# A change to a kernel

A Trainium2 kernel in raw Bass. Each change is traced through the code before it is run; then its result is given, and at the end why.

## The inputs

From the reference program:

~~~python
kernel_name = 'mk_xattn_ffn_d2_seqx_r4_b95a49'
~~~

The reference program's inputs, by name, type and shape:

~~~text
x: float32 [4, 512, 512]
ctx_512: float32 [4, 512, 128]
mask_SxS2_bk1: bool [512, 512]
mask_BxS2_bf0: bool [4, 512]
L0_xattn_Wq: float32 [128, 128]
L0_xattn_bq: float32 [128]
L0_xattn_Wk: float32 [128, 128]
L0_xattn_bk: float32 [128]
L0_ffn_w_gate: float32 [1408, 512]
L0_ffn_w_up: float32 [1408, 512]
L0_ffn_w_down: float32 [512, 1408]
L0_ffn_up_reorder_index: int32 [512]
L0_ffn_down_reorder_index: int32 [1408]
L1_xattn_Wq: float32 [2048, 512]
L1_xattn_w_kc_q: float32 [16, 128, 384]
L1_xattn_w_kc_kv: float32 [16, 128, 128]
L1_xattn_W_qr: float32 [16, 384, 64]
L1_xattn_W_kr: float32 [16, 128, 64]
L1_xattn_Wo: float32 [512, 2048]
L1_ffn_Wr: float32 [32, 512]
L1_ffn_U: float32 [32, 512, 16]
L1_ffn_V: float32 [32, 16, 512]
L1_ffn_attr: float32 [32, 32]
L1_ffn_Wa: float32 [1, 32]
~~~

## The kernel

This version passes the check below. Parts that the changes do not touch are left out, as marked.

~~~python
from contextlib import ExitStack
import numpy as np
import concourse.bass as bass
from concourse import mybir
P = 128
B, S, D = 4, 512, 512
T = B * S
NT = T // P
TPB = S // P
KC = D // P
DC = 128
FF = 1408
FC = FF // P
H = 16
# ... lines 15 to 31 left out
AX_X = mybir.AxisListType.X
# ... lines 33 to 35 left out
def ring(ctx, nc):
    def sb(name, shape, dt=F32):
        return ctx.enter_context(nc.sbuf_tensor(name, shape, dt))
    def ps(name, shape, dt=F32):
        return ctx.enter_context(nc.psum_tensor(name, shape, dt))
    def sem(name):
        return ctx.enter_context(nc.semaphore(name))
# ... lines 43 to 56 left out
def stage_masked_attention(nc, sem, clear_stale, d, x_res, mean, rstd, ident, tok, w_in):
    with ExitStack() as ctx:
        sb, ps, _ = ring(ctx, nc)
# ... lines 60 to 71 left out
        qT = sb("a_qT", [P, S])
# ... lines 73 to 86 left out
        x_loaded = [sem(f"a_x_loaded{b}") for b in range(B)]
# ... lines 88 to 226 left out
        def _(dve):
            def statistics(b):
                first = (2 * TPB + 2) * b
                dve.wait_ge(x_loaded[b], 16)
                for n in range(TPB * b, TPB * (b + 1)):
                    dve.bn_stats(stats[:, n, :], x_res[:, n, :]).then_inc(stats_done, 1)
                dve.wait_ge(stats_done, first + TPB)
                for n in range(TPB * b, TPB * (b + 1)):
                    dve.bn_aggr(mv[:, n, :], stats[:, n, :]).then_inc(stats_done, 1)
                dve.wait_ge(stats_done, first + 2 * TPB)
                tiles = slice(TPB * b, TPB * (b + 1))
                dve.tensor_scalar(var_eps[:, tiles], mv[:, tiles, 1], LN_EPS, None, ALU.add).then_inc(stats_done, 1)
                dve.tensor_scalar(neg_mean[:, tiles], mv[:, tiles, 0], -1.0, None, ALU.mult).then_inc(stats_done, 1)
            def update(n, s):
# ... lines 241 to 243 left out
                dve.scalar_tensor_tensor(x_res[:, n, :], prob[:, s, :], rinv[:, s:s + 1], x_res[:, n, :],
                                         ALU.mult, ALU.add, accum_out=tok["sum"][:, n:n + 1]).then_inc(x_done, 1)
            def tile(n, t, b):
# ... lines 247 to 250 left out
                dve.scalar_tensor_tensor(z[:, s, :], ps_s[:, s, :], -SCALE, xn[:, s, :], ALU.mult, ALU.mult).then_inc(z_scaled, 1)
                dve.wait_ge(z_scaled, n + 1)
                dve.wait_ge(bias_mm, n + 1)
                dve.tensor_tensor_reduce(z[:, s, :], z[:, s, :], ps_bias[:, s, :], 1.0, 3.0e38, ALU.add, ALU.min, nmax[:, s:s + 1]).then_inc(max_done, 1)
                if n:
                    update(n - 1, 1 - s)
            for b in range(B):
                statistics(b)
# ... lines 259 to 262 left out
SQUARE_LAG = 5
ROUNDER = 2.0 ** 20
# ... lines 265 to 271 stand in the diff
        raw, raw_d, gathered, down_loaded = w_in["raw"], w_in["raw_d"], w_in["gathered"], w_in["down_loaded"]
        top = sb("w_top", [P, N + KC])
        scale = sb("w_scale", [P, N + KC])
# ... lines 275 to 280 left out
        neg_mean, tok_sq = tok["neg_mean"], tok["sq"]
# ... lines 282 to 287 left out
        ps_t = ps("w_pst", [P, SLOTS, 1024], BF16)
        mid_weights = sb("w_midweights", [P, 2, MID_WIDTH])
        out_weights = sb("w_outweights", [P, 2, HEAD_WIDTH - MID_WIDTH])
# ... lines 291 to 299 stand in the diff
        halves = sem("w_halves")
# ... lines 301 to 316 left out
        kept = sem("w_kept")
# ... lines 318 to 321 left out
        mid_done = sem("w_mid_done")
# ... lines 323 to 328 left out
        b_lo = sem("w_b_lo")
        b_stored = [sem(f"w_b_stored{s}") for s in range(2)]
        PIECES = ((0, 4), (4, 8), (8, FC))
        DOWN = N + NT
        ALL = DOWN + KC * len(PIECES)
        LAG = 2
        TOPS = ((0, 2), (2, 7), (7, 14), (14, N))
# ... lines 336 to 476 left out
        def _(pe):
# ... lines 478 to 484 left out
            def head_out(k):
                pe.wait_ge(out_loaded[k % 2], 16 * (k // 2 + 1))
                after(pe, b_lo, k - 1)
                pe.matmul(ps_b[:, k % 2, :], out_weights[:, k % 2, :DC], out_weights[:, k % 2, DC:], start=True, stop=True).then_inc(b_mm, 1)
            def head_queries(k):
                pe.wait_ge(wq_loaded[k % 2], 16 * (k // 2 + 1))
                pe.wait_ge(mid_done, k + 1)
# ... lines 492 to 496 left out
            def heads(o):
                if (k := head_at(o)) is not None:
                    head_mid(k)
                if (k := head_at(o - 1)) is not None:
# ... lines 501 to 509 stand in the diff
                    pe.wait_ge(scales, 3 * len(TOPS) + 1)
                    pe.transpose(ps_st, scale[:], identf[:])
                for k in range(blocks(o)):
                    ins = pe.transpose(ps_t[:, o % SLOTS, k * P:(k + 1) * P], q[:, o % SLOTS, k * P:(k + 1) * P], ident_b[:])
                ins.then_inc(turned, 1)
        @block.vector
        def _(dve):
            def make_scales(rows, g):
                dve.wait_ge(maxima, g + 1)
                dve.tensor_scalar(scale[:, rows], top[:, rows], 1.0 / FP8_MAX, None, ALU.mult).then_inc(scales, 1)
                dve.wait_ge(scales, 3 * g + 1)
                dve.reciprocal(inv[:, 0, rows], scale[:, rows]).then_inc(scales, 1)
                dve.wait_ge(scales, 3 * g + 2)
                dve.tensor_scalar(inv[:, 1, rows], inv[:, 0, rows], ROUNDER, None, ALU.mult).then_inc(scales, 1)
            def weight_tops(g):
                first, last = TOPS[g]
                dve.tensor_reduce(top[:, first:last], raw[:, first:last, :], AX_X, ALU.max, apply_absolute_value=True).then_inc(maxima, 1)
# ... lines 527 to 570 left out
            for o in range(ALL + 3):
# ... lines 572 to 586 left out
                if o < ALL:
                    shift_item(o)
                if 0 < o <= ALL:
                    round_item(o - 1)
# ... lines 591 to 597 stand in the diff
        up = sb("g_up", [P, 2, FF])
        big = sb("g_big", [P, 2, FF], BF16)
        hq = sb("g_hq", [P, 2, FF], BF16)
        hqT = sb("g_hqT", [P, 2, FC, P], BF16)
        htop = sb("g_htop", [P, 3, 5])
# ... lines 603 to 609 stand in the diff
        gate_mm = sem("g_gate_mm")
        up_mm = sem("g_up_mm")
        gate_out = sem("g_gate_out")
# ... lines 613 to 629 left out
        x_done = sem("g_x_done")
# ... lines 631 to 638 left out
        block = ctx.enter_context(nc.Block())
        @block.sync
        def _(sp):
            load_next(sp)
            x_rows = x_out.rearrange("(n p) c -> p n c", p=P)
            for b in range(B - 1):
                sp.wait_ge(x_done, TPB * (b + 1))
                sp.dma_start(x_rows[:, TPB * b:TPB * (b + 1), :], x_res[:, TPB * b:TPB * (b + 1), :]).then_inc(x_stored, 16)
# ... lines 647 to 656 stand in the diff
            pool.memset(htop_steps[:, 1:2], 1.0 / FP8_MAX / ROUNDER).then_inc(steps_made, 1)
            def step(n):
                if runs(n - 1):
# ... lines 660 to 664 left out
                    pool.tensor_tensor(gate[:, m % 3, :], gate[:, m % 3, :], up[:, m % 2, :], ALU.mult).then_inc(prod_done, 1)
                if runs(n - 4):
                    m = n - 4
                    pool.wait_ge(y_out, m + 1)
                    pool.tensor_tensor(y[:, m % 2, :], y[:, m % 2, :], scale_rows[:, 2 * FF:2 * FF + D], ALU.mult).then_inc(y_weighed, 1)
                    pool.wait_ge(y_weighed, m + 1)
                    pool.tensor_tensor(x_res[:, m, :], x_res[:, m, :], y[:, m % 2, :], ALU.add).then_inc(x_done, 1)
# ... lines 672 to 677 stand in the diff
                    m = n - 2
                    act.wait_ge(inverted, m + 1)
                    after(act, hrounded, m - 1)
                    act.activation(big[:, m % 2, :], gate[:, m % 3, :], ACT.Abs, scale=htop[:, m % 3, 4:5]).then_inc(hbig, 1)
                    act.activation(gate[:, m % 3, :], gate[:, m % 3, :], ACT.Copy, scale=htop[:, m % 3, 3:4]).then_inc(hscaled, 1)
                    act.activation(y_scale[:, m:m + 1], htop[:, m % 3, 1:2], ACT.Copy, scale=out_scale[:, m:m + 1]).then_inc(y_scaled, 1)
# ... lines 684 to 689 left out
                if runs(n - 4):
# ... lines 691 to 694 left out
                    act.activation(y[:, m % 2, :], ps_y[:], ACT.Copy, scale=y_scale[:, m:m + 1]).then_inc(y_out, 1)
# ... lines 696 to 700 left out
                if runs(n - 1):
                    m = n - 1
                    act.wait_ge(htops, m + 1)
                    act.activation(htop[:, m % 3, 1:3], htop_steps[:], ACT.Copy, scale=htop[:, m % 3, 0:1]).then_inc(steps_scaled, 1)
# ... lines 705 to 708 left out
        def _(pe):
            def hidden(n, base, bank, free, done):
                after(pe, free, n)
                for j, (a, b) in enumerate(CH):
                    for c in range(KC):
                        ins = pe.matmul(bank[:, j, :b - a], qT[:, n, c, :], w_guT[:, c, base + a:base + b], start=(c == 0), stop=(c == KC - 1))
                ins.then_inc(done, 1)
            def turn_hidden(n, g):
                a, b = TURNS[g]
                if g == 0:
                    pe.wait_ge(hrounded, n + 1)
                after(pe, hqT_done, 2 * n + g)
# ... lines 721 to 727 stand in the diff
                    turn_hidden(n - 3, 0)
                if runs(n + 1):
                    hidden(n + 1, 0, ps_g, gate_out, gate_mm)
                if runs(n - 3):
                    turn_hidden(n - 3, 1)
                if runs(n + 1):
                    hidden(n + 1, FF, ps_u, up_out, up_mm)
# ... lines 735 to 788 left out
E = 32
RE = 16
TOP = 2
def expert_buffers(sb, sem):
    return {
        "xT_or_u": sb("l_xT_or_e_uw", [P, KC, 2, S], F32R),
        "kst_or_v": sb("l_kst_or_e_vw", [P, 2, 2, 2, S], F32R),
        "raw_r": sb("e_rawr", [P, KC, E]),
        "r_w": sb("e_rw", [P, KC, 4, E], F32R),
        "x_first": sb("l_xraw_or_e_xfirst", [P, TPB, D]),
# ... lines 799 to 804 stand in the diff
        "rstd": sb("e_rstd", [P, 2, 2]),
# ... lines 806 to 813 left out
        "x_loaded": sem("e_first_x_loaded"),
        "u_hi": sem("e_u_hi"),
        "u_lo": sem("e_u_lo"),
# ... lines 817 to 834 left out
def expert_statistics(dve, e_in, q, tiles):
    s, first, done = q % 2, 5 * q, e_in["stats_done"]
    for t in range(2):
        dve.bn_stats(e_in["stats"][:, s, t, :], tiles[t]).then_inc(done, 1)
    for t in range(2):
        dve.wait_ge(done, first + t + 1)
        dve.bn_aggr(e_in["mv"][:, s, t, :], e_in["stats"][:, s, t, :]).then_inc(done, 1)
    dve.wait_ge(done, first + 4)
    dve.tensor_scalar(e_in["var_eps"][:, s, :], e_in["mv"][:, s, :, 1], LN_EPS, None, ALU.add).then_inc(done, 1)
def expert_power(pool, e_in, q):
    pool.wait_ge(e_in["stats_done"], 5 * (q + 1))
    pool.tensor_tensor(e_in["rstd"][:, q % 2, :], e_in["var_eps"][:, q % 2, :], e_in["half"][:], ALU.pow).then_inc(e_in["rstd_done"], 1)
def latent_buffers(sb, sem, acc):
    kv_rows = sb("l_kvrows", [P, KC, E * RE])
    tables = sb("l_tables", [P, KC, D])
    return {
        "kv_rows": kv_rows[:].rearrange("p c n -> p (c n)").rearrange("p (n c) -> p n c", c=DC),
        "cos": tables[:, 0, :].rearrange("p (n c) -> p n c", c=DC),
        "sin": tables[:, 1, :].rearrange("p (n c) -> p n c", c=DC),
# ... lines 854 to 859 stand in the diff
        "kr_loaded": sem("l_kr_loaded"),
        "a_loaded": sem("l_a_loaded"),
        "x_loaded": sem("l_first_x_loaded"),
        "x_stored": sem("l_x2_stored"),
    }
def load_latent(sp, d, scr, l_in):
    sp.dma_start(l_in["kv_rows"][:], d["ctx"].rearrange("(n p) c -> p n c", p=P)).then_inc(l_in["rows_loaded"], 16)
    sp.dma_start(l_in["cos"][:], d["rope_cos"].rearrange("(n p) c -> p n c", p=P)).then_inc(l_in["rows_loaded"], 16)
    sp.dma_start(l_in["sin"][:], d["rope_sin"].rearrange("(n p) c -> p n c", p=P)).then_inc(l_in["rows_loaded"], 16)
    sp.dma_start(l_in["kr_raw"][:], d["kr_pairs"].rearrange("h p n -> p h n")).then_inc(l_in["kr_loaded"], 16)
    for h in range(2):
        sp.dma_start(l_in["a_w"][:, h].rearrange("p a c n -> p (a c n)").bitcast(F32), scr["a"][h]).then_inc(l_in["a_loaded"], 16)
def stage_latent_attention(nc, sem, clear_stale, d, scr, x_out, ident, l_in, e_in):
    UNITS, HEADS, ITERS = 32, 8, B * H // 8
    TURN_LAG, PV_LAG, OUT_LAG = 2, 6, 23
    QUAD = 4
    with ExitStack() as ctx:
        sb, ps, _ = ring(ctx, nc)
        out_w = sb("l_outw", [P, 2, QUAD, 2, D], F32R)
        a_w, acc, kv_rows, kr_raw = l_in["a_w"], l_in["acc"], l_in["kv_rows"], l_in["kr_raw"]
# ... lines 880 to 902 left out
        mv = sb("l_mv", [P, 2])
# ... lines 904 to 909 stand in the diff
        ps_s = ps("l_pss", [P, 2, S])
        ps_p = ps("l_psp", [P, 2, S])
        ps_qk = ps("l_psqk", [P, S])
        ps_c = ps("l_psc", [P, 2, S])
        ps_o = ps("l_pso", [P, D])
# ... lines 915 to 920 left out
        x_loaded = [sem(f"l_x_loaded{s}") for s in range(2)]
# ... lines 922 to 928 left out
        x_stored = sem("l_x_stored")
# ... lines 930 to 944 left out
        first_turned = sem("l_first_turned")
        first_hi = sem("l_first_hi")
# ... lines 947 to 1027 left out
        def _(sp):
# ... lines 1029 to 1044 left out
            def load_tokens(b):
                for c in range(KC):
                    sp.dma_start(flat(xT[:, c]), one(scr["xT"], b)[:, c * 2 * S:(c + 1) * 2 * S]).then_inc(xT_loaded[c], 16)
            xT_tiles = scr["xT"].rearrange("b p (c a t n) -> b t p c a n", c=KC, a=2, t=TPB)
            def load_next(b, t):
                if not isinstance(b, int) or b or t >= 2:
                    sp.wait_ge(x_normed, TPB * b + t - 1)
                sp.dma_start(x_raw[:, t % 2, :], one(x2, b + 1)[t]).then_inc(x_loaded[t % 2], 16)
            def store_next(b, t):
                sp.wait_ge(x_lo, TPB * b + t + 1)
                sp.dma_start(one(xT_tiles, b + 1)[t].rearrange("p c a n -> p (c a) n"), xT_next[:].rearrange("p c a n -> p (c a) n").bitcast(F32)).then_inc(x_stored, 16)
            def load_keys(b):
                sp.dma_start(flat(kvT), one(scr["kvT"], b)).then_inc(kvT_loaded, 16)
            x2 = scr["x2"].rearrange("(b t p) c -> b t p c", b=B, p=P)
# ... lines 1059 to 1064 stand in the diff
            for c in range(TPB):
                sp.sem_inc(kv_loaded[c], 16)
                sp.sem_inc(acc_loaded[c], 16)
            for c in range(KC):
                sp.sem_inc(xT_loaded[c], 16)
            move_keys(0, 0)
            sp.wait_ge(kr_lo, 2)
            sp.dma_start(scr["kr"].rearrange("h p n -> p h n"), kr_parts.rearrange("p h a n -> p h (a n)").bitcast(F32)).then_inc(kr_stored, 16)
            for b in range(1, B):
                sp.wait_ge(rows_lo, b + 1)
                sp.dma_start(scr["kv"][b], flat(cT[:, b - 1])).then_inc(rows_stored, 16)
                sp.wait_ge(cols_lo, b + 1)
                sp.dma_start(scr["kvT"][b], flat(cT[:, 2 + b])).then_inc(cols_stored, 16)
            sp.wait_ge(kr_stored, 16)
            def batch(b, first=False, last=False):
                for p in range(HP):
# ... lines 1081 to 1104 left out
                    if p == HP - 1 and not last:
                        sp.wait_ge(x_stored, 16 * TPB * (b + 1))
                        load_tokens(b + 1)
                    if not first and p == 1:
                        for c in range(TPB):
                            sp.wait_ge(pv_mm, TPB * H * b - (TPB - 1 - c))
# ... lines 1111 to 1116 left out
            def swap(b, t):
                sp.wait_ge(added, (4 * b - 1) * TPB + t + 1)
                sp.dma_start(one(x3, b - 1)[t], acc[:, t, :]).then_inc(acc_stored[t], 16)
                sp.wait_ge(acc_stored[t], 16 * b)
                sp.dma_start(acc[:, t, :], one(x2, b)[t]).then_inc(acc_loaded[t], 16)
            def load_experts():
                sp.dma_start(l_in["raw_u"][:], d["U"].rearrange("(c p) n -> p c n", p=P)).then_inc(e_in["w_loaded"], 16)
# ... lines 1124 to 1134 stand in the diff
            def unit(n, j):
                if j < UNITS:
                    pool.wait_ge(rinv_done, UNITS * n + j + 1)
                    pool.tensor_tensor(prob[:, j % 4, :], prob[:, j % 4, :], rinv[:, j % 4:j % 4 + 1].broadcast_to([P, S]), ALU.mult).then_inc(normed, 1)
                if in_tail(n, j):
                    if j == UNITS + 5:
# ... lines 1141 to 1152 left out
            pool.wait_ge(l_in["rows_loaded"], 48)
# ... lines 1154 to 1289 left out
        def _(act):
# ... lines 1291 to 1339 left out
            def expert_weights(j):
                if (c := expert_chunk(j, UNITS + 1)) is not None:
                    act.wait_ge(e_in["w_loaded"], 48)
                    act.wait_ge(q_mm, NP_)
                    act.activation(u_w[:, c, 0, :], l_in["raw_u"][:, c, :], ACT.Copy).then_inc(e_in["u_hi"], 1)
                if (c := expert_chunk(j, UNITS + 10)) is not None:
                    act.wait_ge(s_mm, UNITS * ITERS)
                    act.activation(v_w[:, c, 0, :], l_in["raw_v"][:, c, :], ACT.Copy).then_inc(e_in["v_hi"], 1)
                    if c == 0:
                        for part in (0, 2):
# ... lines 1350 to 1355 stand in the diff
                    act.activation(e_xT[:, 0, :, 0, t * P:(t + 1) * P], ps_s[:, t, :].rearrange("p (c n) -> p c n", n=P), ACT.Copy).then_inc(e_in["xT_hi"], 1)
            def split_rows(b):
                act.wait_ge(rope_done, 4 * b + 4)
                act.activation(rows_parts(b, 0), kv_rows[:, TPB * b:TPB * (b + 1), :], ACT.Copy).then_inc(rows_hi, 1)
# ... lines 1360 to 1368 stand in the diff
            split_cols(0)
# ... lines 1370 to 1374 left out
            for b in range(2, B):
# ... lines 1376 to 1379 left out
        def _(dve):
# ... lines 1381 to 1396 left out
            def unit(n, j):
# ... lines 1398 to 1407 left out
                if j % 4 == 3 and (at := out_step(n, j - 1)) is not None:
# ... lines 1409 to 1411 left out
                    dve.wait_ge(acc_loaded[t], 16 * (q_index // (H // QUAD) + 1))
                    dve.wait_ge(added, TPB * q_index + t) if not isinstance(n, int) or n or quad or t else None
                    dve.tensor_tensor(acc[:, t, :], out_bank(n, quad, t)[:], acc[:, t, :], ALU.add).then_inc(added, 1)
                if j < UNITS:
                    invert(n, j)
                if j % 4 == 2 and (at := lagged(n, j, PV_LAG + 4)) is not None:
# ... lines 1418 to 1421 left out
                if (np := next_pair(n, j)) is not None:
# ... lines 1423 to 1428 stand in the diff
                    dve.bn_stats(stats[:], x_raw[:, j // 8, :]).then_inc(x_stats, 1)
# ... lines 1430 to 1432 left out
                    dve.tensor_scalar(var_eps[:], mv[:, 1:2], LN_EPS, None, ALU.add).then_inc(x_stats, 1)
# ... lines 1434 to 1436 left out
                if i == 3:
                    dve.wait_ge(rstd_done, k + 1)
                    after(dve, x_turned, k)
                    dve.tensor_scalar(xn[:], x_raw[:, j // 8, :], mv[:, 0:1], x_rstd[:], ALU.subtract, ALU.mult).then_inc(x_normed, 1)
            def expert_weights(j):
                if (c := expert_chunk(j, UNITS + 1)) is not None:
                    dve.wait_ge(e_in["u_hi"], c + 1)
                    dve.tensor_tensor(u_w[:, c, 1, :], l_in["raw_u"][:, c, :], u_w[:, c, 0, :].bitcast(F32), ALU.subtract).then_inc(e_in["u_lo"], 1)
                if (c := expert_chunk(j, UNITS + 10)) is not None:
                    dve.wait_ge(e_in["v_hi"], c + 1)
                    dve.tensor_tensor(v_w[:, c, 1, :], l_in["raw_v"][:, c, :], v_w[:, c, 0, :].bitcast(F32), ALU.subtract).then_inc(e_in["v_lo"], 1)
# ... lines 1448 to 1453 stand in the diff
                    expert_statistics(dve, e_in, 0, [x_raw[:, t, :] for t in range(2)])
                if (t := j - (UNITS + 9)) in (0, 1):
                    dve.wait_ge(e_in["rstd_done"], 1)
                    dve.wait_ge(turned, UNITS * ITERS)
                    dve.tensor_scalar(e_xn[:, t, :], x_raw[:, t, :], e_in["mv"][:, 0, t, 0:1], e_in["rstd"][:, 0, t:t + 1], ALU.subtract, ALU.mult).then_inc(e_in["normed"], 1)
                if (t := j - (UNITS + 17)) in (0, 1):
# ... lines 1460 to 1464 left out
            def split_rows(b):
                dve.wait_ge(rows_hi, b + 1)
                dve.tensor_tensor(rows_parts(b, 1), kv_rows[:, TPB * b:TPB * (b + 1), :], rows_parts(b, 0).bitcast(F32), ALU.subtract).then_inc(rows_lo, 1)
# ... lines 1468 to 1470 left out
            dve.sem_inc(out_mm, TPB)
            dve.wait_ge(l_in["x_loaded"], 16)
# ... lines 1473 to 1496 left out
            for b in range(2, B):
# ... lines 1498 to 1500 left out
def stage_routed_experts(nc, sem, clear_stale, d, x_in, out, ident, acc, e_in):
    PAIRS = NT // 2
    with ExitStack() as ctx:
        sb, ps, _ = ring(ctx, nc)
# ... lines 1505 to 1513 stand in the diff
        sc = sb("e_sc", [P, 2, 2, E])
# ... lines 1515 to 1518 left out
        ex = sb("e_ex", [P, 2, 2, E])
        g = sb("e_g", [P, 2, 4, 2, E])
# ... lines 1521 to 1524 left out
        ps_x = ps("e_psx", [P, D])
        ps_t = ps("e_pst", [P, 2, D])
# ... lines 1527 to 1537 stand in the diff
        xT_hi = e_in["xT_hi"]
        xT_lo = e_in["xT_lo"]
# ... lines 1540 to 1554 left out
        def tile_x(n):
            if n < TPB:
                return e_in["x_first"][:, n, :]
            return x_mid[:, n - TPB, :] if n < NT - TPB else acc[:, n - (NT - TPB), :]
        def rows_of(q):
            return (2 * q, 2 * q + 1) if 0 <= q < PAIRS else ()
        scores = ps_r[:2 * E, :2 * P]
        def turned_scores(t):
            return ps_r[:, 2 * P + 2 * E * t:2 * P + 2 * E * (t + 1)]
        block = ctx.enter_context(nc.Block())
        @block.sync
# ... lines 1566 to 1573 stand in the diff
                sp.wait_ge(res_done, n + 1)
                sp.dma_start(out_rows[n], res[:, n % 2, :]).then_inc(stored[n % 2], 16)
            for s in range(2):
                sp.wait_ge(stored[s], 16 * (NT // 2))
            clear_stale(sp)
        @block.gpsimd
        def _(pool):
            pool.iota(order[:], pattern=[[1, E]], base=0, channel_multiplier=0, allow_small_or_imprecise_dtypes=True).then_inc(setup, 1)
            for q in range(2, PAIRS):
                expert_power(pool, e_in, q)
        @block.scalar
        def _(act):
# ... lines 1586 to 1594 left out
            for q in range(PAIRS + 1):
                s = q % 2
                for n in rows_of(q - 1):
                    keep_hT(n)
                if q < PAIRS:
# ... lines 1600 to 1608 stand in the diff
                    act.wait_ge(route, ROUTE_STEPS * q + 2)
                    for t in range(2):
                        act.activation(ex[:, s, t, :], sc[:, s, t, :], ACT.Exp, bias=nbest[:, s, t:t + 1], accum_out=total[:, s, t:t + 1]).then_inc(exp_done, 1)
                if q + 1 < PAIRS:
                    keep_xT(2 * q + 3)
        @block.tensor
        def _(pe):
# ... lines 1616 to 1630 left out
            def turn_scores(q):
                pe.wait_ge(route_kept, q + 1)
# ... lines 1633 to 1643 stand in the diff
            def turn_hidden(n):
                pe.wait_ge(hid_done, n + 1)
                after(pe, hT_lo, n - 1)
                for c in range(KC):
                    ins = pe.transpose(ps_t[:, n % 2, c * P:(c + 1) * P], hid[:, n % 2, c * P:(c + 1) * P], ident[:])
# ... lines 1649 to 1656 left out
            pe.wait_ge(e_in["u_lo"], KC)
            pe.wait_ge(e_in["r_hi"], 3)
# ... lines 1659 to 1678 stand in the diff
                    values(n)
                for n in rows_of(q):
                    turn_hidden(n)
        @block.vector
        def _(dve):
            def statistics(q):
                if 2 * q < NT - TPB and 2 * q % TPB == 0:
                    dve.wait_ge(x_loaded[2 * q // TPB - 1], 16)
                expert_statistics(dve, e_in, q, [tile_x(n) for n in rows_of(q)])
            def normalize(n):
# ... lines 1689 to 1691 left out
                dve.tensor_scalar(xn[:, t, :], tile_x(n), mv[:, s, t, 0:1], rstd[:, s, t:t + 1], ALU.subtract, ALU.mult).then_inc(normed, 1)
# ... lines 1693 to 1696 left out
                                  xT[:, s, :, 0, cols].bitcast(F32), ALU.subtract).then_inc(xT_lo, 1)
            def split_hT(n):
# ... lines 1699 to 1715 stand in the diff
                return a.rearrange("p (t o) -> p t o", o=1).broadcast_to([P, 2, E])
            def choose(q):
                s, base = q % 2, ROUTE_STEPS * q
                dve.wait_ge(route_turned, q + 1)
                dve.tensor_reduce(sc[:, s], ps_r[:, 2 * P:2 * P + 4 * E].rearrange("p (t a e) -> p t e a", t=2, a=2), AX_X, ALU.add).then_inc(route, 1)
                dve.wait_ge(route, base + 1)
                dve.tensor_reduce(nbest[:, s, :], sc[:, s], AX_X, ALU.max, negate=True).then_inc(route, 1)
# ... lines 1723 to 1751 left out
            def gate(q):
                s, base = q % 2, ROUTE_STEPS * q
                dve.tensor_tensor(g[:, s, 2], g[:, s, 1], wide(aw[:, 3, :]), ALU.mult).then_inc(route, 1)
                dve.wait_ge(route, base + 18)
                dve.tensor_reduce(small[:, s, 4, :], g[:, s, 2], AX_X, ALU.add).then_inc(route, 1)
                dve.wait_ge(route, base + 19)
                dve.tensor_scalar(y_gate[:, 2 * q:2 * q + 2], small[:, s, 4, :], 0.2, 0.9, ALU.mult, ALU.add).then_inc(route, 1)
            def weigh_hidden(n):
                dve.wait_ge(hid_mm, n + 1)
                after(dve, hid_turned, n - 1)
                dve.tensor_tensor(hid[:, n % 2, :].rearrange("p (e r) -> p e r", r=RE), ps_h[:, n % 2, :].rearrange("p (e r) -> p e r", r=RE),
                                  g[:, n // 2 % 2, 1, n % 2, :].rearrange("p (e o) -> p e o", o=1).broadcast_to([P, E, RE]), ALU.mult).then_inc(hid_done, 1)
            def output(n):
# ... lines 1765 to 1767 left out
                dve.scalar_tensor_tensor(res[:, n % 2, :], ps_v[:, n % 2, :], y_gate[:, n:n + 1], tile_x(n), ALU.mult, ALU.add).then_inc(res_done, 1)
            for q in range(PAIRS + 1):
                before, ahead = rows_of(q - 1), rows_of(q + 1)
                for t in range(2):
                    if before:
# ... lines 1773 to 1781 stand in the diff
                        dve.wait_ge(setup, 1)
                    choose(q)
                if ahead:
                    split_xT(ahead[0])
                if q < PAIRS:
                    weigh(q)
                    for n in rows_of(q):
                        weigh_hidden(n)
# ... lines 1790 to 1798 stand in the diff
    step = np.float32(1.0) / np.float32(10000.0) ** (np.arange(0, DC, 2, dtype=np.float32) / np.float32(DC))
    angle = np.arange(S, dtype=np.float32)[:, None] * step[None, :]
# ... lines 1801 to 1812 left out
class Stages:
# ... lines 1814 to 1816 left out
    def sem(self, name):
        self.shared.append(self.lasting.enter_context(self.nc.semaphore(name)))
        return self.shared[-1]
    def run(self, build, *args):
        before, stale = self.held, self.used
        self.held, self.used = ExitStack(), []
        def sem(name):
            self.used.append(self.held.enter_context(self.nc.semaphore(name)))
            return self.used[-1]
        build(self.nc, sem, lambda sp: clear(sp, stale), *args)
        before.close()
# ... lines 1828 to 1834 left out
def program(nc, d, out):
    stages = Stages(nc)
    with ExitStack() as ctx:
        sb, _, _ = ring(ctx, nc)
        ident = sb("ident", [P, P])
        scr = {
# ... lines 1841 to 1849 left out
        with ExitStack() as late:
            with ExitStack() as first:
                def far(name, shape, dt=F32):
                    return first.enter_context(nc.sbuf_tensor(name, shape, dt, side="right"))
                tok = {"sum": far("tok_sum", [P, NT]), "neg_mean": far("tok_negmean", [P, NT]), "sq": far("tok_sq", [P, NT])}
                x_res = far("x_res", [P, NT, D])
                mean = far("mean", [P, NT])
                rstd = far("rstd", [P, NT])
                with ExitStack() as loads:
# ... lines 1859 to 1877 stand in the diff
            stages.run(stage_latent_attention, d, scr, scr["x3"], ident, l_in, e_in)
        stages.run(stage_routed_experts, d, scr["x3"], out, ident, acc, e_in)
    stages.end()
def head_weights(inputs):
    def rows_by_chunks(a):
        return a.reshape(H, QC, P, -1).transpose(0, 2, 1, 3).reshape(H, P, -1)
# ... lines 1884 to 1933 left out
~~~

## The check

Each version is built for the chip and then run in the instruction-level simulator with its race detector on. The run must end, and the outputs must be finite and agree with the reference within bounds. A version can fail by a data race, a semaphore race, a deadlock, NaN or inf, wrong values, a read of memory that it has not written, or a refusal by the build. The simulator fills memory that was never written with NaN and refuses most reads of bytes that still belong to an earlier tile.

## Change 1, to the kernel above

~~~diff
--- before.py
+++ after.py
@@ -265,7 +265,7 @@
 SUBNORMAL_ROUNDER = 1.5 * 2.0 ** 14
 SLOTS = 4
 SCALES_SLOT = (2 * FC + 9) % SLOTS
-def stage_quantize(nc, sem, clear_stale, d, scr, x_res, rstd, tok, w_guT, w_dT, scale_rows, ident_b, qT, out_scale, w_in):
+def stage_quantize(nc, sem, clear_stale, d, scr, x_res, rstd, tok, w_guT, w_dT, scale_rows, ident_b, qT, out_scale, w_in, ps_first):
     N = 2 * FC
     with ExitStack() as ctx:
         sb, ps, _ = ring(ctx, nc)
@@ -291,9 +291,9 @@
         mid = sb("w_mid", [P, 2, R])
         a_parts = sb("w_aparts", [P, 2, KC, 2, R], F32R)
         b_parts = sb("w_bparts", [P, 2, 2, D], F32R)
-        ps_m = ps("w_psm", [P, 512])
+        ps_m = ps_first[:, 0, :]
         ps_a = ps("w_psa", [P, KC, 2, R])
-        ps_b = ps("w_psb", [P, 2, D])
+        ps_b = ps_first[:, 1:, :]
         ps_st = ps_t[:N + KC, SCALES_SLOT, :].bitcast(F32)[:, 2 * P:3 * P]
         scale_dram = nc.dram_tensor("w_scale_rows", [N + KC, P], F32).ap()
         ids = sem("w_ids")
@@ -501,9 +501,20 @@
                     head_out(k)
                 if (k := head_at(o - 3)) is not None:
                     head_queries(k)
+            def first_gate(j):
+                if j == 0:
+                    pe.wait_ge(kept, DOWN)
+                    pe.wait_ge(mid_done, H)
+                else:
+                    pe.wait_ge(b_lo, H - 2 + j)
+                a, b = ((0, 512), (512, 1024), (1024, FF))[j]
+                for c in range(KC):
+                    pe.matmul(ps_first[:, j, :b - a], qT[:, 0, c, :], w_guT[:, c, a:b], start=(c == 0), stop=(c == KC - 1))
             pe.wait_ge(ids, 4)
             for o in range(ALL):
                 heads(o)
+                if o >= ALL - 4 and o < ALL - 1:
+                    first_gate(o - (ALL - 4))
                 pe.wait_ge(rounded, o + 1)
                 reuse(pe, kept, o)
                 if o == SCALES_AT:
@@ -591,7 +602,7 @@
                 heads(o)
             dve.wait_ge(tok_scales, 4)
             dve.wait_ge(rounded, ALL)
-def stage_quantized_gated(nc, sem, clear_stale, d, x_res, w_guT, w_dT, scale_rows, ident_b, qT, out_scale, x_out, x_stored, load_next, hand_over):
+def stage_quantized_gated(nc, sem, clear_stale, d, x_res, w_guT, w_dT, scale_rows, ident_b, qT, out_scale, x_out, x_stored, load_next, hand_over, ps_g):
     with ExitStack() as ctx:
         sb, ps, _ = ring(ctx, nc)
         gate = sb("g_gate", [P, 3, FF])
@@ -603,7 +614,7 @@
         htop_steps = sb("g_htopsteps", [P, 2])
         y_scale = sb("g_yscale", [P, NT])
         y = sb("g_y", [P, 2, D])
-        ps_g = ps("g_psg", [P, 3, 512])
+        warm = sb("g_warm", [P, NT])
         ps_u = ps("g_psu", [P, 3, 512])
         ps_t = ps("g_pst", [P, 1024], BF16)
         ps_y = ps("g_psy", [P, D])
@@ -647,10 +658,10 @@
                 if b == 0:
                     hand_over(sp)
             clear_stale(sp)
+            sp.wait_ge(x_stored, 16 * (B - 1))
             for n in range(NT - TPB, NT):
                 sp.wait_ge(x_done, n + 1)
                 sp.dma_start(x_rows[:, n, :], x_res[:, n, :]).then_inc(x_stored, 16)
-            sp.wait_ge(x_stored, 16 * (B - 1 + TPB))
         @block.gpsimd
         def _(pool):
             pool.memset(htop_steps[:, 0:1], 1.0 / FP8_MAX).then_inc(steps_made, 1)
@@ -672,6 +683,7 @@
             steps(step)
         @block.scalar
         def _(act):
+            act.activation(warm[:], out_scale[:], ACT.Silu)
             act.wait_ge(steps_made, 2)
             def step(n):
                 if runs(n - 2):
@@ -721,7 +733,7 @@
                 for c in range(a, b):
                     ins = pe.transpose(ps_t[:, (c - a) * P:(c - a + 1) * P], hq[:, n % 2, c * P:(c + 1) * P], ident_b[:])
                 ins.then_inc(hturned, 1)
-            hidden(0, 0, ps_g, gate_out, gate_mm)
+            pe.sem_inc(gate_mm, 1)
             hidden(0, FF, ps_u, up_out, up_mm)
             def step(n):
                 if runs(n - 3):
@@ -799,6 +811,10 @@
         "pT_or_work": sb("l_pT_or_e_work", [P, 2, 2, TPB, S], F32R),
         "prob_or_rows": sb("l_prob_or_e_rows", [P, 4, S]),
         "half": sb("e_half", [P, 2]),
+        "aw": sb("e_aw", [P, 4, E]),
+        "aw_loaded": sem("e_aw_loaded"),
+        "aw_done": sem("e_aw_done"),
+        "aw_exp": sem("e_aw_exp"),
         "stats": sb("e_stats", [P, 2, 2, 6]),
         "mv": sb("e_mv", [P, 2, 2, 2]),
         "var_eps": sb("e_vareps", [P, 2, 2]),
@@ -854,6 +870,8 @@
         "kr_raw": tables[:, 2:].rearrange("p c n -> p (c n)").rearrange("p (h n) -> p h n", n=P),
         "raw_u": kv_rows,
         "raw_v": tables,
+        "attr": kv_rows[:, :2, :].rearrange("p c n -> p (c n)").rearrange("p (e a) -> p e a", e=E),
+        "wa": kv_rows[:, 2, :32],
         "a_w": sb("l_aw", [P, 2, 2, KC, P], F32R),
         "acc": acc,
         "rows_loaded": sem("l_rows_loaded"),
@@ -904,6 +922,7 @@
         var_eps = sb("l_vareps", [P, 1])
         m_half = sb("l_mhalf", [P, 1])
         x_rstd = sb("l_xrstd", [P, 1])
+        warm = sb("l_warm", [P, 1])
         nmax = sb("l_nmax", [P, 4])
         rsum = sb("l_rsum", [P, 4])
         rinv = sb("l_rinv", [P, 4])
@@ -1059,6 +1078,7 @@
             x3 = x_out.rearrange("(b t p) c -> b t p c", b=B, p=P)
             for t in range(2):
                 load_next(0, t)
+            sp.wait_ge(l_in["x_stored"], 16 * (B - 1 + TPB))
             sp.sem_inc(kvT_loaded, 16)
             for s in range(2):
                 sp.sem_inc(w_loaded[s], 32)
@@ -1124,11 +1144,16 @@
                 sp.dma_start(l_in["raw_v"][:], d["V"].rearrange("(c p) n -> p c n", p=P)).then_inc(e_in["w_loaded"], 16)
                 sp.dma_start(e_in["raw_r"][:], d["WrT"].rearrange("(c p) n -> p c n", p=P)).then_inc(e_in["w_loaded"], 16)
                 sp.dma_start(e_in["x_first"][:], x_out.rearrange("(n p) c -> p n c", p=P)[:, :TPB, :]).then_inc(e_in["x_loaded"], 16)
+            def load_gates():
+                sp.wait_ge(e_in["u_lo"], KC)
+                sp.dma_start(l_in["attr"], d["attr"].rearrange("(o e) a -> o e a", o=1).broadcast_to([P, E, 32])).then_inc(e_in["aw_loaded"], 16)
+                sp.dma_start(l_in["wa"], d["Wa"].broadcast_to([P, 32])).then_inc(e_in["aw_loaded"], 16)
             batch(0, first=True)
             with sp.Fori(1, B - 1) as b:
                 batch(b)
             batch(B - 1, last=True)
             load_out(3, TPB * (4 * B - 1))
+            load_gates()
             clear_stale(sp)
         @block.gpsimd
         def _(pool):
@@ -1350,6 +1375,9 @@
                             act.activation(r_w[:, :, part, :], e_in["raw_r"][:], ACT.Copy).then_inc(e_in["r_hi"], 1)
                         act.activation(r_w[:, :, 3, :], e_in["raw_r"][:], ACT.Copy, scale=0.0).then_inc(e_in["r_hi"], 1)
             def expert_tokens(j):
+                if j == UNITS + 15:
+                    act.wait_ge(e_in["aw_done"], 2)
+                    act.activation(e_in["aw"][:, 1, :], e_in["aw"][:, 0, :], ACT.Exp, scale=-1.0).then_inc(e_in["aw_exp"], 1)
                 if (t := j - (UNITS + 16)) in (0, 1):
                     act.wait_ge(e_in["x_turned"], t + 1)
                     act.wait_ge(pv_mm, TPB * H * B)
@@ -1360,9 +1388,11 @@
             def split_cols(b):
                 act.wait_ge(rows_turned, b + 1)
                 act.activation(cols_parts(b, 0), ps_c[:, b % 2, :], ACT.Copy).then_inc(cols_hi, 1)
+            act.activation(warm[:], ident[:, :1], ACT.Exp)
             act.wait_ge(l_in["kr_loaded"], 16)
             act.activation(kr_w[:, :, 0, :], kr_raw[:, :2, :], ACT.Copy).then_inc(kr_hi, 1)
             act.activation(kr_parts[:, :, 0, :], kr_raw[:], ACT.Copy).then_inc(kr_hi, 1)
+            act.wait_ge(l_in["x_stored"], 16 * (B - 1 + TPB))
             for t in range(TPB):
                 act.wait_ge(first_turned, t + 1)
                 act.activation(xT[:, :, 0, t * P:(t + 1) * P], first_banks[t].rearrange("p (c n) -> p c n", n=P), ACT.Copy).then_inc(first_hi, 1)
@@ -1423,6 +1453,7 @@
                     prepare(np[0], np[1], j % 8)
                 if in_tail(n, j):
                     expert_weights(j)
+                    expert_gates(j)
                     expert_tokens(j)
                 if i == 1:
                     dve.wait_ge(x_loaded[j // 8], 16 * (n + 1))
@@ -1448,6 +1479,19 @@
                     if c == 0:
                         dve.wait_ge(e_in["r_hi"], 1)
                         dve.tensor_tensor(r_w[:, :, 1, :], e_in["raw_r"][:], r_w[:, :, 0, :].bitcast(F32), ALU.subtract).then_inc(e_in["r_lo"], 1)
+            def expert_gates(j):
+                aw, aw_done = e_in["aw"], e_in["aw_done"]
+                if j == UNITS + 14:
+                    dve.wait_ge(e_in["aw_loaded"], 32)
+                    dve.tensor_tensor(l_in["attr"], l_in["attr"], l_in["wa"].rearrange("p (o a) -> p o a", o=1).broadcast_to([P, E, 32]), ALU.mult).then_inc(aw_done, 1)
+                    dve.wait_ge(aw_done, 1)
+                    dve.tensor_reduce(aw[:, 0, :], l_in["attr"], AX_X, ALU.add).then_inc(aw_done, 1)
+                if j == UNITS + 19:
+                    dve.wait_ge(e_in["aw_exp"], 1)
+                    dve.tensor_scalar(aw[:, 2, :], aw[:, 1, :], 1.0, None, ALU.add).then_inc(aw_done, 1)
+                    dve.wait_ge(aw_done, 3)
+                    dve.reciprocal(aw[:, 3, :], aw[:, 2, :]).then_inc(aw_done, 1)
+                    dve.wait_ge(aw_done, 4)
             def expert_tokens(j):
                 if j == UNITS + 5:
                     dve.wait_ge(e_in["x_loaded"], 16)
@@ -1505,9 +1549,7 @@
         work = expert_views(e_in)
         u_w, v_w, r_w, xT, hT, xn, hid = (work[name] for name in ("u_w", "v_w", "r_w", "xT", "hT", "xn", "hid"))
         mv, rstd = e_in["mv"], e_in["rstd"]
-        attr = sb("e_attr", [P, E, 32])
-        wa = sb("e_wa", [P, 32])
-        aw = sb("e_aw", [P, 4, E])
+        aw = e_in["aw"]
         order = sb("e_order", [P, E])
         x_mid = sb("e_x", [P, NT - 2 * TPB, D])
         scT = sb("e_scT", [2 * E, 2 * P])
@@ -1527,11 +1569,8 @@
         ps_r = ps("e_psr", [P, 512])
         ps_h = ps("e_psh", [P, 2, E * RE])
         ps_v = ps("e_psv", [P, 2, D])
-        a_loaded = sem("e_a_loaded")
         x_loaded = [sem(f"e_x_loaded{b}") for b in range(2)]
         setup = sem("e_setup")
-        aw_done = sem("e_aw_done")
-        aw_exp = sem("e_aw_exp")
         rstd_done = e_in["rstd_done"]
         normed = e_in["normed"]
         x_turned = e_in["x_turned"]
@@ -1566,8 +1605,6 @@
         def _(sp):
             out_rows = out.rearrange("(n p) c -> n p c", p=P)
             x_rows = x_in.rearrange("(n p) c -> p n c", p=P)
-            sp.dma_start(attr[:], d["attr"].rearrange("(o e) a -> o e a", o=1).broadcast_to([P, E, 32])).then_inc(a_loaded, 16)
-            sp.dma_start(wa[:], d["Wa"].broadcast_to([P, 32])).then_inc(a_loaded, 16)
             for b in range(2):
                 sp.dma_start(x_mid[:, TPB * b:TPB * (b + 1), :], x_rows[:, TPB * (b + 1):TPB * (b + 2), :]).then_inc(x_loaded[b], 16)
             for n in range(NT):
@@ -1600,9 +1637,6 @@
                     act.wait_ge(route_mm, q + 1)
                     after(act, route_turned, q)
                     act.activation(scT[:], scores, ACT.Copy).then_inc(route_kept, 1)
-                    if q == 0:
-                        act.wait_ge(aw_done, 2)
-                        act.activation(aw[:, 1, :], aw[:, 0, :], ACT.Exp, scale=-1.0).then_inc(aw_exp, 1)
                 if q + 1 < PAIRS:
                     keep_xT(2 * q + 2)
                 if q < PAIRS:
@@ -1633,11 +1667,13 @@
                 for t in range(2):
                     ins = pe.transpose(turned_scores(t), scT[:, t * P:(t + 1) * P], ident[:2 * E, :2 * E])
                 ins.then_inc(route_turned, 1)
-            def hidden(n):
+            def hidden(n, between=None):
                 pe.wait_ge(xT_lo, n + 1)
                 after(pe, hid_done, n - 1)
                 cols = slice(n % 2 * P, (n % 2 + 1) * P)
                 for c in range(KC):
+                    if between is not None and c == KC // 2:
+                        between()
                     for m, (a, b) in enumerate(passes):
                         ins = pe.matmul(ps_h[:, n % 2, :], xT[:, n // 2 % 2, c, a, cols], u_w[:, c, b, :], start=(c == 0 and m == 0), stop=(c == KC - 1 and m == 2))
                 ins.then_inc(hid_mm, 1)
@@ -1659,20 +1695,17 @@
             pe.wait_ge(e_in["r_lo"], 1)
             pe.wait_ge(e_in["v_lo"], KC)
             for q in range(PAIRS + 1):
-                if q == 0:
-                    hidden(0)
                 if q < PAIRS:
                     scores_of(q)
-                if 0 < q < PAIRS:
+                if q == 0:
+                    hidden(0, between=lambda: turn_scores(0))
+                elif q < PAIRS:
                     hidden(2 * q)
+                    turn_scores(q)
                 if q < PAIRS:
-                    if q:
-                        turn_scores(q)
                     if q + 1 < PAIRS:
                         turn_x(2 * q + 2)
                     hidden(2 * q + 1)
-                    if q == 0:
-                        turn_scores(q)
                     if q + 1 < PAIRS:
                         turn_x(2 * q + 3)
                 for n in rows_of(q - 1):
@@ -1699,17 +1732,6 @@
                 dve.wait_ge(hT_hi, n + 1)
                 dve.tensor_tensor(hT[:, n % 2, :, 1, :], ps_t[:, n % 2, :].rearrange("p (c n) -> p c n", n=P),
                                   hT[:, n % 2, :, 0, :].bitcast(F32), ALU.subtract).then_inc(hT_lo, 1)
-            def gate_logits():
-                dve.wait_ge(a_loaded, 32)
-                dve.tensor_tensor(attr[:], attr[:], wa[:].rearrange("p (o a) -> p o a", o=1).broadcast_to([P, E, 32]), ALU.mult).then_inc(aw_done, 1)
-                dve.wait_ge(aw_done, 1)
-                dve.tensor_reduce(aw[:, 0, :], attr[:], AX_X, ALU.add).then_inc(aw_done, 1)
-            def gate_values():
-                dve.wait_ge(aw_exp, 1)
-                dve.tensor_scalar(aw[:, 2, :], aw[:, 1, :], 1.0, None, ALU.add).then_inc(aw_done, 1)
-                dve.wait_ge(aw_done, 3)
-                dve.reciprocal(aw[:, 3, :], aw[:, 2, :]).then_inc(aw_done, 1)
-                dve.wait_ge(aw_done, 4)
             def wide(a):
                 return a.rearrange("p (o e) -> p o e", o=1).broadcast_to([P, 2, E])
             def each(a):
@@ -1773,9 +1795,7 @@
                         split_hT(before[t])
                     if ahead:
                         normalize(ahead[t])
-                if q == 0:
-                    gate_logits()
-                if q + 2 < PAIRS:
+                if q and q + 2 < PAIRS:
                     statistics(q + 2)
                 if q < PAIRS:
                     if q == 0:
@@ -1790,9 +1810,9 @@
                 if ahead:
                     split_xT(ahead[1])
                 if q < PAIRS:
-                    if q == 0:
-                        gate_values()
                     gate(q)
+                if q == 0:
+                    statistics(2)
                 for n in before:
                     output(n)
 def latent_tables():
@@ -1859,19 +1879,20 @@
                     sb_in, _, _ = ring(loads, nc)
                     w_in = weight_buffers(sb_in, stages.sem)
                     stages.run(stage_masked_attention, d, x_res, mean, rstd, ident, tok, w_in)
+                    ps_first = first.enter_context(nc.psum_tensor("w_heads_or_g_psg", [P, 3, 512], F32))
                     w_guT = far("w_guT", [P, KC, 2 * FF], BF16)
                     w_dT = far("w_dT", [P, FC, D], BF16)
                     scale_rows = far("scale_rows", [P, 2 * FF + D])
                     ident_b = far("ident_b", [P, P], BF16)
                     qT = far("tokens_qT", [P, NT, KC, P], BF16)
                     out_scale = far("out_scale", [P, NT])
-                    stages.run(stage_quantize, d, scr, x_res, rstd, tok, w_guT, w_dT, scale_rows, ident_b, qT, out_scale, w_in)
+                    stages.run(stage_quantize, d, scr, x_res, rstd, tok, w_guT, w_dT, scale_rows, ident_b, qT, out_scale, w_in, ps_first)
                 acc = sb("l_acc", [P, TPB, D])
                 sb_late, _, _ = ring(late, nc)
                 l_in = latent_buffers(sb_late, stages.sem, acc)
                 stages.run(stage_quantized_gated, d, x_res, w_guT, w_dT, scale_rows, ident_b, qT, out_scale,
                            scr["x2"], l_in["x_stored"], lambda sp: load_latent(sp, d, scr, l_in),
-                           lambda sp: sp.dma_start(l_in["acc"][:], x_res[:, :TPB, :]).then_inc(l_in["x_loaded"], 16))
+                           lambda sp: sp.dma_start(l_in["acc"][:], x_res[:, :TPB, :]).then_inc(l_in["x_loaded"], 16), ps_first)
             def far_late(name, shape, dt=F32):
                 return ctx.enter_context(nc.sbuf_tensor(name, shape, dt, side="right"))
             e_in = expert_buffers(far_late, stages.sem)
~~~

### Trace

1. Hunks in order.
- `stage_quantize` takes `ps_first`; `ps_m` becomes its bank 0, `ps_b` its banks 1 and 2.
- `first_gate(j)` puts token tile 0's gate products in those banks at o = ALL-4..ALL-2.
- The gated stage takes `ps_first` as `ps_g` and adds `g_warm`. The final `x_stored` wait becomes 48 before the last four stores. A Silu warm-up is added, and `pe.sem_inc(gate_mm, 1)` replaces `hidden(0, 0, ...)`.
- `aw` and its three semaphores move to `expert_buffers`; `attr` and `wa` become views of `kv_rows`.
- The latent stage gains `l_warm`, two waits for `x_stored` >= 112, `load_gates`, an ACT exponential at UNITS+15, and DVE `expert_gates` at UNITS+14 and +19.
- The routed stage loses its gate code, reorders PE at q = 0, and moves `statistics(2)`.
- `program` allocates `ps_first` in `first`.

2. PSUM space. Quantize: `ps_t` is 4 x 1024 x 2 = 8192 bytes, 4 banks; `ps_first` takes 3, the same as the old `ps_m` plus `ps_b`. `ps_a` is unchanged, so the sum is unchanged. Gated: 3 + 3 + 1 + 1 = 8. Latent: 2+2+1+2+1 = 8, and `stages.run(stage_latent_attention, ...)` stands outside `with ExitStack() as first`, so `ps_first` is gone by then. Space closes.

3. Can `first_gate` overwrite a live head? Constants: N = 22, DOWN = 38, ALL = 50, so j = 0, 1, 2 run at o = 46, 47, 48.
- j = 0 targets bank 0 and waits `mid_done` >= 16, all heads' mids.
- j = 1 targets bank 1, `ps_b[:, 0]`, last used by head 14; the wait is `b_lo` >= 15.
- j = 2 targets bank 2, `ps_b[:, 1]`, last used by head 15; the wait is `b_lo` >= 16.

The existing `after(pe, b_lo, k - 1)` guards the same two-deep rotation, one count per head. Widths 512, 512 and 384 each fit one bank.

4. Are its operands ready? `kept` >= 38 covers 22 gate/up items and 16 token items, by the same count that `reuse(pe, kept, o)` uses. The bodies that raise `kept` are left out. Operands `qT[:, 0, c, :]` and `w_guT[:, c, a:b]` match `hidden(0, 0, ...)`, whose base is 0.

5. Could those waits deadlock? PE at o = 48 waits for head 15's `b_lo`, so `head_out(15)` must be issued at or before 48. `heads(o)` runs before `first_gate` in the same trip. If head 15's mid falls at o = 46, its output is at 47 and its queries at 49, the last trip. `head_at` and the DVE head body are left out, so this is consistent but not proved.

6. Does `sem_inc(gate_mm, 1)` claim too much? It is a sequencer action, and the Trainium skill's PSUM page warns that such an increment is no completion signal for earlier matmuls. However, the matmuls were issued in the preceding block, and items 48 and 49 still follow them with `ins.then_inc(turned, 1)`. The skill's TensorE page states that matmuls complete in program order, so `turned` reaching 50 implies their completion. DVE's last lines wait `rounded`; the consumer of the last `turned` values is left out, but it must copy the items into `w_dT` before the stage is finished. Counting still gives gate_mm = 1 for tile 0, then 2 from `hidden(1, ...)`.

7. The postponed store wait. Stores of batches 0..2 give 48, waited before four more, total 112. In the latent stage `load_next(0, t)` reads `one(x2, 1)[t]`, batch 1, which has landed by the 48. Later x2 reads follow SP's 112 wait.

8. Is `x_res` overwritten while the last stores read it? On the right side `tok` takes 192 bytes and `x_res` 32768 below it. Tiles 12..15 span 192..8384 bytes below the top. `expert_buffers` begins there with `xT_or_u`, 16384 bytes; `kst_or_v` then covers 16384..32768. `raw_r` (512) and `r_w` (2048) follow, so `x_raw`/`x_first` starts 35328 below the top, clear of `x_res`'s 32960. Thus SP's early `x_raw` loads are safe. Writes to `xT` come first from ACT's `first_turned` loop, behind `act.wait_ge(l_in["x_stored"], 16 * (B - 1 + TPB))`; the low half subtracts the high half, so it follows `first_hi`. `load_tokens` is on SP after its wait. This closes, and `aw` is inserted later in the order, so nothing here shifts.

9. Warm-ups. `g_warm` and `out_scale` are both [128,16]; `l_warm` and `ident[:, :1]` are both [128,1]. `out_scale` is a result of the preceding quantize stage, and `ident` has served an earlier stage. Nobody reads either output.

10. `load_gates` into `kv_rows`. `attr` is 2 x 512 = 1024 = 32 x 32 floats; `wa` is in chunk 2, disjoint. `raw_u` is read by ACT (`u_hi`) and then DVE (`u_lo`); `u_lo` >= 4 means both finished. DVE waits `aw_loaded` >= 32, the full sum of two DMAs, so a partial count cannot pass.

11. Does DVE at UNITS+14 = 46 block its own supplier? SP needs `load_out(3, 60)` and `u_lo` = 4. `load_out`'s body is left out; if 60 is an `added` count, it means quad 14 is finished. With OUT_LAG 23 and DVE using j-1, quad 14 ends at j = 15+24 = 39, and quad 15 runs j = 43..55. The weights must therefore arrive before j = 46. `u_lo` chunks start at 33 and precede in DVE order, though their stride is left out. No cycle appears.

12. Does j reach UNITS+19 = 51? Quad 15's last addition is at j = 55, so yes. The chain is `aw_done` 1, 2, then ACT's `aw_exp` 1, then `aw_done` 3, 4, with a wait after each dependent write. `aw[:, 3]` is complete before the routed stage reads it as `wide(aw[:, 3, :])`.

13. Routed PE at q = 0: `scores_of(0)`, half of `hidden(0)`, `turn_scores(0)`, the other half. Tokens 0 and 1 were prepared in the latent tail. `route_kept` needs `route_mm` and ACT only, not `hid_mm`, so no cycle. The transposes target `ps_r`, while the open group is in `ps_h[:, 0]`, exactly one bank of 512 floats; the skill's PSUM page limits clearing to the written bank, so partial sums survive.

14. `statistics(2)` now ends trip 0. `normalize(4)` is first needed in trip 1, after Pool's `expert_power(2)`, which needs `stats_done` 15. Slot 0 was last read for tiles 0 and 1 in the latent tail. `statistics(3)` still runs in trip 1, so order 2, 3, 4 and the counts hold.

15. Space: `e_aw` adds 512 bytes through the latent stage; the total cannot be formed. Three semaphores become lasting; that count is also left out.

16. Weighing: the riskiest accesses are ACT's early write into `xT` over in-flight `x_res` stores, closed by its 112 wait, and `first_gate`'s bank reuse, closed by `mid_done` and `b_lo`. Remaining doubt is the unseen head schedule and space. The forecast is a pass.

Verdict before the run: it passes the check (chance of passing: 80 in 100).

### Result

The version passed the check.

## Why change 1 passed

A near version failed with a data race:

~~~text
RaceCondition: Single-core race (core 0)
WRITE(l_xT_or_e_uw) without proper synchronization with prior op READ(x_res) that updates l_x2_stored to 64, but this WRITE only waited on l_x2_stored >= 48. The prior op is SDMA packets on HWDGE queue of SP (qSPDynamicHW) engines 0,1,2,3,4,5,6,7,8,9,10,11,12,13,14,15 (#97 on engine 0).
Prior Instruction I-2214 :  SP DMACopy wait:S[g_x_done]>=13 out=[dt.float32@s_x2_set+786432:[[512, 128], [1, 512]]] in=[dt.float32@x_res_set+6144:[[8192, 128], [1, 512]]] queue=qSPDynamicHW mode=Copy oob_is_err=True cce_op=AluOpType.bypass single_packet=False ant_dge_precooked=True  update:S[l_x2_stored]+=16
[cut]
~~~

From that version to this one:

~~~diff
--- before.py
+++ after.py
@@ -1393,4 +1393,5 @@
             act.activation(kr_w[:, :, 0, :], kr_raw[:, :2, :], ACT.Copy).then_inc(kr_hi, 1)
             act.activation(kr_parts[:, :, 0, :], kr_raw[:], ACT.Copy).then_inc(kr_hi, 1)
+            act.wait_ge(l_in["x_stored"], 16 * (B - 1 + TPB))
             for t in range(TPB):
                 act.wait_ge(first_turned, t + 1)
~~~

It holds because the new kernel lets batch 3's four stores run on into the latent stage without letting anything overwrite their source too early. The gated stage now waits only for `16 * (B - 1)` = 48, then issues four stores of 16 each, ending at 112. Each may still be reading `x_res` when the next stage starts.

The easiest place to break is ACT's first-token loop, whose activation writes `xT`. By the printed sizes, tiles 12 to 15 of `x_res` lie 192 to 8384 bytes from the right end and `xT_or_u` takes the first 16384, assuming the right side packs from its end.

The near version lacked one line: ACT's `act.wait_ge(l_in["x_stored"], 16 * (B - 1 + TPB))`. Its message reports a write to `l_xT_or_e_uw` that had waited only for 48, against the I-2214 read at `x_res_set+6144`, which is tile 12 (6144 / 512) and brings the count to 64. The writer is cut from the message; it is likely that ACT activation. SP's own 112 wait did not order it.

The rule is the message's, and the DMA page agrees: a DMA's full semaphore count shows it finished, a lower one does not. With 112 reached, all seven transfers are complete. The old kernel waited for 112 inside the gated stage.

The trace in hindsight. The forecast was right. Step 8 decided it: it put the in-flight tiles under `xT` and closed the overlap with ACT's 112 wait, the very line the near version lacks. Step 8 on the low half, step 5 on the head schedule, step 6 on the consumer of the last `turned` values and step 11 on `load_out` and `out_step` rested on left-out lines. The pass settles, for the simulator, the space and semaphore totals of step 15, the absence of a deadlock in steps 5 and 11, and the ordering assumed in steps 6 and 8. It says nothing about the chip.

To carry over. When a change moves a completion wait past a stage boundary, find each engine that first writes memory overlapping the DMA's source, and check that this engine's own waits reach the full count, directly or through a later signal of an engine that waited for it, since a wait on the issuing queue alone does not order the others.
